# A change to a kernel

A Trainium2 kernel in raw Bass. Each change is traced through the code before it is run; then its result is given, and at the end why.

## The inputs

The reference program's inputs, by name, type and shape:

~~~text
L0_attn_x: float32 [4, 1024, 128]
L0_attn_w_q: float32 [128, 128]
L0_attn_w_k: float32 [128, 128]
L0_attn_w_v: float32 [128, 128]
L0_ffn_wg: float32 [128, 8]
L0_ffn_W: float32 [8, 128, 128]
L0_ffn_b: float32 [8, 128]
L1_attn_Wu: float32 [128, 128]
L1_attn_bu: float32 [128]
L1_attn_Wv: float32 [128, 128]
L1_attn_bv: float32 [128]
L1_attn_W1: float32 [64, 64]
L1_attn_b1: float32 [64]
L1_attn_W2: float32 [64, 64]
L1_attn_b2: float32 [64]
L1_attn_W3: float32 [64, 128]
L1_attn_b3: float32 [128]
L1_attn_Wo: float32 [128, 128]
L1_attn_bo: float32 [128]
L1_ffn_Wg: float32 [128, 8]
L1_ffn_W1: float32 [8, 128, 256]
L1_ffn_b1: float32 [8, 256]
L1_ffn_W2: float32 [8, 256, 128]
L1_ffn_b2: float32 [8, 128]
~~~

## The kernel

This version passes the check below. Parts that the changes do not touch are left out, as marked.

~~~python
from contextlib import ExitStack
import numpy as np
import concourse.bass as bass
from concourse import mybir
F32 = mybir.dt.float32
BF16 = mybir.dt.bfloat16
I32 = mybir.dt.int32
ALU = mybir.AluOpType
ACT = mybir.ActivationFunctionType
X = mybir.AxisListType.X
P = 128
D = 128
B, L = 4, 1024
T = B * L
NT = T // P
J = L // P
E = 8
CAP = T // E
H1 = 256
ROWW = D + 1
SLOTS0 = E * CAP
TILES0 = SLOTS0 // P
UNROLL = 8
HT = NT // 2
# ... lines 25 to 27 left out
FAR = 65536.0
FO = 64
KS = (0, 4, 2, 10, 1, 9, 5, 13)
NC = len(KS)
NFFT = 2 * L
RC = float(np.sqrt(0.5))
TC = float(np.cos(np.pi / 8))
TAU = float(np.tan(np.pi / 8))
HALF = 2
W = (B // HALF) * D
VGW = D + E
SCALE = float(D) ** -0.5
CONST = {}
# ... lines 41 to 48 left out
NCONST = _const_columns()
# ... lines 50 to 72 left out
    iv[0, 1, 0] = (-1.0) ** t
    iv[0, 2, 64:] = 2 * np.cos(th8).T
    iv[0, 3, 64:] = 2 * np.sin(th8).T
    iv[0] /= NFFT
    lay = lambda m: np.ascontiguousarray(m.transpose(2, 0, 1, 3).reshape(P, -1), np.float32)
    return lay(fw), lay(iv)
def rope_tables():
    theta = np.float32(10000.0 ** (-2.0 * (np.arange(D // 2) - 1.0) / D))
    ang = np.arange(L, dtype=np.float32)[:, None] * theta.astype(np.float32)[None, :]
    ang = ang.astype(np.float64)
    co = np.repeat(np.cos(ang), 2, axis=1).T
    si = np.repeat(np.sin(ang), 2, axis=1).T * np.where(np.arange(D) % 2, -1.0, 1.0)[:, None]
    return np.ascontiguousarray(np.stack([co, si], 1).reshape(P, -1), np.float32)
def position_table():
    pos = np.arange(L, dtype=np.float32)[:, None]
    div = np.exp(np.arange(0, FO, 2, dtype=np.float32) * np.float32(-(np.log(np.float32(10000.0)) / np.float32(FO))),
                 dtype=np.float64).astype(np.float32)
    ang = (pos * div.astype(np.float32)).astype(np.float32).astype(np.float64)
    pe = np.zeros((L, FO), np.float32)
    pe[:, 0::2] = np.sin(ang)
    pe[:, 1::2] = np.cos(ang)
    return np.ascontiguousarray(pe.T)
def constants():
    c = np.zeros((P, NCONST), np.float32)
    p = np.arange(P)
    put = lambda name, v: c.__setitem__((slice(None), slice(*CONST[name])), np.broadcast_to(v, (P, CONST[name][1] - CONST[name][0])))
    put("ident", np.eye(P))
    put("before", (p[:, None] < p[None, :]))
    put("mask", np.where(p[None, :] > p[:, None], -1e38, 0.0))
    e = np.arange(E)
    put("rank", E - e)
    put("e_cap", e * CAP)
    put("carry", np.tile(np.arange(NT) > 0, E))
    put("carry_half", np.tile(np.arange(HT) > 0, E))
    t = np.arange(L, dtype=np.float32).reshape(J, P).T
    put("decay", 0.5 * np.exp(np.float32(-0.01) * t))
    put("minus_half", -0.5)
    put("tile_no", np.arange(TILES1H))
    token = np.arange(T).reshape(NT, P).T
    c = c.view(np.int32)
    for name, v in (("token", token), ("token2", 2 * token), ("token2b", 2 * token + 1)):
        c[:, slice(*CONST[name])] = v
    return c.view(np.float32)
R0_REL, R0_OH, R0_CUM = 2, 6, 11
R1_AT, R1_STEPS = 15, 30
R1_REL, R1_M2, R1_OH, R1_CUM = 2, 7, 12, 18
def routing_step(h, step):
    return R1_AT + R1_STEPS * h + step
RAD_F = 22
N_L1W = E + 4
FILT_RADIX_AT, FILT_DFT_AT = 3, 6
SPLIT_AT = 9
GATES_AT = (24, 25, 29)
NORM_AT = {23: [(0, 0), (0, 1)], 24: [(1, 0), (1, 1)], 27: [(2, 0)], 28: [(2, 1)]}
COUNTS_AT = 27
PARTS = (slice(0, 96), slice(32, 64), slice(64, 96), slice(64, 96))
MOE0_FROM = 8
GROUP = CAP // P
ADD_BEFORE_MAX = {22: (4, 8), 23: (12, 16), 25: (20, 24), 29: (24, 28), 31: (28, 30)}
ADD_BEHIND_ROW = {21: (0, 4), 22: (8, 12), 24: (16, 20)}
ROUTING_BEFORE_MAX = {26: 6, 28: 8}
ROUTING_BEHIND_ROW = {26: 6, 27: 10, 28: R1_STEPS}
W_RING = 6
RING_PAIRS = W_RING // 2
W_COLS = H1 + 2 + 3 * D
B1_AT, W2_AT, B2_AT = H1, H1 + 2, H1 + 2 + 2 * D
PAIRS1 = TILES1 // 2
RING = (16, 15)
LAYER_TURNS = 16 * TILES0 // RING[0]
def turn(l, n):
    return 16 * (n // RING[l] + 1) + l * LAYER_TURNS
def projections_at(n):
    at = {1: [(0, 1)]}
    for b in range(1, B):
        at[J * b - 4] = [(b, 0)]
        at[J * b - 2] = [(b, 1)]
    return at.get(n, [])
def gates_at(n):
    return n in GATES_AT
def expert0_at(n):
    return [n - MOE0_FROM] if 0 <= n - MOE0_FROM < E else []
BV_AT, BU_AT, BO_AT = 0, D, 2 * D
NBIAS = 3 * D
PRELUDE = -3
VU_ORDER = (0, 1, 2, 3, 8, 9, 10, 11, 4, 5, 12, 13, 6, 7, 14, 15)
FORWARD_AT, INVERSE_AT, BACK_AT = (None, 4), (0, 8), (14, 21)
RADIX_FIRST = 10
RADIX_AT = {0: 6, 1: 6, 2: 5, 3: 5, 4: 1, 5: 1, 6: 1, 7: 1}
RADIX_AT.update({r: 5 if r in (8, 9, 10, 14, 15, 16) else 4 for r in range(8, 21)})
SUM_AT, SUM_PIECES = 26, 4
SCATTER_IN_PRELUDE, SCATTER_PIECES = 12, 2
NORM_IN_SCATTER = (4, 12)
FIRST_INV_MATS = {3: (0, 1), 5: (2, 3), 14: (4, 5, 6, 7)}
INV_MATS_AFTER, FW_MATS_AFTER = 24, 16
BACK_A_AFTER = 58
ISSUES_APART = 2
ISSUES_APART_IN_ROUNDS = 2
def conv_at(r):
    if r == PRELUDE:
        vu = [("vu", k) for k in range(len(VU_ORDER))]
        return (vu[:5] + [("t", 2 * B - 2), ("t", 2 * B - 1)] + vu[5:8] + [("g", B - 1)] + vu[8:12] + [("rc", 2)] + vu[12:]
                + [("fw", c) for c in range(NC)])
    if FORWARD_AT[1] <= r < FORWARD_AT[1] + NC // 2:
        return [("fw", NC + 2 * (r - FORWARD_AT[1]) + u) for u in range(2)]
    for h in range(HALF):
        at = INVERSE_AT[h]
        if at <= r < at + NC // 2:
            return [("inv", NC * h + 2 * (r - at) + u) for u in range(2)]
        k = r - BACK_AT[h]
        if 0 <= k <= 4:
            return ([("yt", 4 * h + k)] if k < 4 else []) + ([("wo", 4 * h + k - 1)] if k else [])
    return []
def two_layer_kernel(nc, x_in, cst_in, rope_in, fw_in, iv_in, pe_in, wqk_in, wvg_in, w0_in, b0_in,
                     fsmall_in, wv_in, wu_in, wg1_in, bvuo_in, wo_in,
                      w12_in, out):
    ctx = ExitStack()
    with ctx:
        def sb(name, shape, dt=F32):
            return ctx.enter_context(nc.sbuf_tensor(name, shape, dt))
        def ps(name, shape):
            return ctx.enter_context(nc.psum_tensor(name, shape, F32))
        def sem(name):
            return ctx.enter_context(nc.semaphore(name))
        slots0 = nc.dram_tensor("slots0", (SLOTS0, ROWW), F32, kind="Internal").ap()
        slots1 = nc.dram_tensor("slots1", (SLOTS1, ROWW), F32, kind="Internal").ap()
        moe0 = nc.dram_tensor("moe0", (T, D), F32, kind="Internal").ap()
        moe1 = nc.dram_tensor("moe1", (2 * T, D), F32, kind="Internal").ap()
        xres = sb("xres", [P, NT, D])
        row = sb("row", [P, NT, ROWW])
        xT = sb("xT", [P, T])
        cst = sb("cst", [P, NCONST])
        identb = sb("identb", [P, P], BF16)
        beforeb = sb("beforeb", [P, P], BF16)
        maskb = sb("maskb", [P, P], BF16)
        onesb = sb("onesb", [P, P], BF16)
        w0 = sb("w0", [P, E, D])
        bias = sb("bias", [P, NBIAS])
        biasb = sb("biasb", [P, NBIAS], BF16)
        pickb = sb("pickb", [P, P], BF16)
        w12 = sb("w12", [P, E, W_COLS])
        ring = sb("ring", [P, W_RING * W_COLS])
        wv = sb("wv", [P, D])
        wu = sb("wu", [P, D])
        wg1 = sb("wg1", [P, E])
# ... lines 217 to 254 left out
        WORK = 17408
        work = sb("work", [P, WORK])
        place = [0]
        def part(n, shape=None, **kw):
            a = work[:, place[0]:place[0] + n]
            place[0] += n
            assert place[0] <= WORK
            return a.rearrange(shape, **kw) if shape else a
# ... lines 263 to 302 left out
        S = [ps(f"psS{n}", [P, 2, 512]) for n in range(2)]
        TP = [ps(f"psT{n}", [P, 512]) for n in range(2)]
        O = [ps(f"psO{n}", [P, 512]) for n in range(2)]
        SB = [S[0][:, 0, :], S[0][:, 1, :], S[1][:, 0, :], S[1][:, 1, :]]
        def col(name, shape=None, **kw):
            a = cst[:, CONST[name][0]:CONST[name][1]]
            return a.rearrange(shape, **kw) if shape else a
        def table(k, half=None):
            a = tables[:, k, :, :].rearrange("p e i -> p (e i)")
            return (a if half is None else a[:, 0:E * HT]).rearrange("p (e i) -> p e i", e=E)
        def logits(half=None):
            a = lg[:, :, :].rearrange("p e i -> p (e i)")
            return (a if half is None else a[:, E * HT * half:E * HT * (half + 1)]).rearrange("p (e i) -> p e i", e=E)
        def one_hots(half=None):
            a = ohb[:, :, :].rearrange("p e i -> p (e i)")
            return a if half is None else a[:, 0:E * HT]
        REL, SCORE, EXPL, OH1, OH2, CUM = range(6)
        def ei(a):
            return a[:, :, :].rearrange("p e i -> p i e")
        def flat(a):
            return a[:, :, :].rearrange("p e i -> p (e i)")
        def over_e(a, n=NT):
            return a[:, 0:n].unsqueeze(1).to_broadcast([P, E, n])
        def over_i(name, n=NT):
            return col(name).unsqueeze(2).to_broadcast([P, E, n])
# ... lines 328 to 374 left out
        rope_done = sem("rope_done")
        s_full = sem("s_full")
        max_done = sem("max_done")
        exp_done = sem("exp_done")
        bias_done = sem("bias_done")
        pt_full = sem("pt_full")
        pt_act = sem("pt_act")
        pt_dve = sem("pt_dve")
        o_full = sem("o_full")
        rrec_done = sem("rrec_done")
        o_done = sem("o_done")
        xs_loaded = [sem(f"xs_loaded{m}") for m in range(RING[0])]
        sent_back = [sem(f"sent_back{m}") for m in range(RING[0])]
        e_t = [sem(f"e_t{l}") for l in range(2)]
        e_xT = [sem(f"e_xT{l}") for l in range(2)]
        e_y = [sem(f"e_y{l}") for l in range(2)]
        e_ys = [sem(f"e_ys{l}") for l in range(2)]
        e_w = sem("e_w")
        e_h = sem("e_h")
        e_ha = sem("e_ha")
        y0_loaded = [sem(f"y0_loaded{g}") for g in range(B)]
        y0_used = sem("y0_used")
        uvg_full = sem("uvg_full")
        uv_taken = sem("uv_taken")
        g_full = sem("g_full")
        lg1_done = sem("lg1_done")
        slot1_ready = sem("slot1_ready")
        expert_ready = sem("expert_ready")
        sent1 = [sem(f"sent1_{n}") for n in range(3)]
        ids2_done = sem("ids2_done")
        rad = sem("rad")
        x_full = sem("x_full")
        pmul = sem("pmul")
        x_free = sem("x_free")
        y_ready = sem("y_ready")
        b_full = sem("b_full")
        b_free = sem("b_free")
        conv_done = sem("conv_done")
        yt_full = sem("yt_full")
        yt_free = sem("yt_free")
        wo_full = sem("wo_full")
        wo_done = sem("wo_done")
        back_a_loaded = [sem(f"back_a_loaded{b}") for b in range(2)]
        back_loaded = [sem(f"back_loaded{n}") for n in range(NT // 8)]
        gated2 = sem("gated2")
        sums_a = sem("sums_a")
        out_a = sem("out_a")
        out_ready = sem("out_ready")
        stored = sem("stored")
        issued = sem("issued")
        T_USES, O_USES = [], []
        for n in range(NT):
            T_USES += [("p", n, c) for c in range((n % J + 4) // 4)]
            if n == FILT_RADIX_AT - 1:
                T_USES += [("h", 0), ("h", 1)]
            if n in (FILT_DFT_AT, FILT_DFT_AT + 1):
                T_USES += [("f", 2 * (n - FILT_DFT_AT) + u) for u in range(2)]
            if n:
                O_USES.append(("o", n - 1))
            T_USES += [("x", e) for e in expert0_at(n)]
            O_USES += [("y", e) for e in expert0_at(n - 1)]
            if gates_at(n):
                g = GATES_AT.index(n)
                T_USES += [("t", 2 * g), ("t", 2 * g + 1)]
                O_USES.append(("g", g))
            if n == COUNTS_AT:
                O_USES.append(("c", 1))
        O_USES.append(("o", NT - 1))
        T_AT = {use: u for u, use in enumerate(T_USES)}
        O_AT = {use: u for u, use in enumerate(O_USES)}
        SECOND = [n for n in range(NT) if n % J >= 4]
        def t_bank(*use):
            return TP[T_AT[use] % 2]
        def o_bank(*use):
            return O[O_AT[use] % 2]
        def pt_full_at(n, c):
            return sum(use[0] == "p" for use in T_USES[:T_AT[("p", n, c)] + 1])
        def wait_emptied(eng, uses, u):
            if u < 2:
                return
            kind, n, *c = uses[u - 2]
            if kind == "p":
                eng.wait_ge(*((pt_dve, SECOND.index(n) + 1) if c[0] else (pt_act, n + 1)))
            elif kind == "c":
                eng.wait_ge(rt, routing_step(n - 1, R1_CUM))
            else:
                if kind == "t":
                    n += 2 * B
                if kind == "h":
                    n = 4 * n + 3
                eng.wait_ge({"h": filt_v_done, "x": e_xT[0], "f": fs_free, "t": tr_free, "g": lg1_done, "o": o_done, "y": e_ys[0]}[kind], n + 1)
        C_USES = [use for r in range(PRELUDE, PAIRS1) for use in conv_at(r)]
        C_AT = {use: u for u, use in enumerate(C_USES)}
        def c_bank(*use):
            return SB[C_AT[use] % 4]
        def wait_c_emptied(eng, *use):
            if C_AT[use] < 4:
                return
            kind, n = C_USES[C_AT[use] - 4]
            if kind == "rc":
                eng.wait_ge(rt, routing_step(n - 1, R1_CUM))
            else:
                done = {"vu": uv_taken, "t": tr_free, "g": lg1_done, "fw": x_free, "inv": b_free, "yt": yt_free, "wo": wo_done}
                eng.wait_ge(done[kind], n + 1 + (2 * B if kind == "t" else 0))
        S_USES = [("pr", 0), ("pr", 1), ("s", 0)]
        for n in range(NT):
            for b, h in projections_at(n):
                S_USES += [("pr", 4 * b + 2 * h + u) for u in range(2)]
            if n + 1 < NT:
                S_USES.append(("s", n + 1))
        LAST_S, seen = {}, {}
        for use in S_USES:
            slot = use[1] % 2 if use[0] == "s" else (use[1] + 1) % 2
            LAST_S[use] = seen.get(slot)
            seen[slot] = use
        def wait_sent_back(eng, l, n):
            eng.wait_ge(sent_back[n % RING[l]], turn(l, n))
        def radix_forward(eng, steps, count, v, a, pm_, ej_, uv_):
            tt, stt = eng.tensor_tensor, eng.scalar_tensor_tensor
            def did(ins):
                ins.then_inc(steps, 1)
                count[0] += 1
                return count[0]
            def after(step):
                eng.wait_ge(steps, step)
# ... lines 500 to 571 left out
            def fill_slots(l, dst, n):
                for i in range(0, n, 8):
                    sp.dma_start(dst[i * P:(i + 8) * P, :].rearrange("(i p) w -> p i w", p=P),
                                 xs[:, :, :]).then_inc(slots_filled[l], 16)
# ... lines 576 to 580 left out
            def load_rows(l, src, n):
                m = n % RING[l]
                if n >= RING[l]:
                    wait_sent_back(sp, l, n - RING[l])
                sp.dma_start(row_slots[l][m], src[n * P:(n + 1) * P, :]).then_inc(xs_loaded[m], 16)
# ... lines 586 to 601 left out
            def wait_sent1(h):
                for s, n in zip(sent1, (HT // 2, HT // 2, HT)):
                    sp.wait_ge(s, 16 * n * (h + 1))
            def load_mats(c, src):
                sp.dma_start(mats[:, c, :, :], src[:, c * 4 * P:(c + 1) * 4 * P]).then_inc(mats_loaded[c], 16)
            def inverse_mats(h, c):
                sp.wait_ge(x_full, NC * h + c + 1)
                load_mats(c, iv_in)
# ... lines 610 to 643 left out
        def _(pool):
# ... lines 645 to 650 left out
            pool.tensor_copy(ids, col("token").bitcast(I32)).then_inc(ids_done, 1)
            def inverse_std(k, a=0, n=J):
                g = slice(J * (k % B) + a, J * (k % B) + a + n)
                pool.wait_ge(aggr_done, J * k + a + n)
                pool.tensor_scalar(veps[:, g], mv[:, g, 1], 1e-5, None, ALU.add).then_inc(veps_done, n)
                pool.wait_ge(veps_done, J * k + a + n)
                pool.tensor_tensor(rstd[:, g], veps[:, g], col("minus_half")[:, 0:n], ALU.pow).then_inc(rstd_done, n)
            n_issued = [0]
            def after_issue(apart=ISSUES_APART):
                n_issued[0] += 1
                if n_issued[0] % apart == 0:
                    pool.wait_ge(issued, n_issued[0])
            def dispatch(h, k, i):
                i += HT * h
                pool.indirect_dma_start(slots1[:, :], bass.IndirectOffsetOnAxis(ap=(slot1, slot2)[k][:, i:i + 1], axis=0),
                                        row[:, i, :], None, bounds_check=SLOTS1 - 1, oob_is_err=False,
                                        engine_sem=issued).then_inc(sent1[2 if k else i % HT // 8], 16)
                after_issue(ISSUES_APART_IN_ROUNDS if h else ISSUES_APART)
            def second_ids(h, g):
                at = slice(HT * h + 8 * g, HT * h + 8 * g + 8)
                pool.wait_ge(sent1[g], 16 * HT // 2 * (h + 1))
                pool.tensor_copy(ids[:, at], col("token2b").bitcast(I32)[:, at]).then_inc(ids_done, 1)
            def scatter_rows(dst, slots, bound, done):
                for i in range(NT):
                    pool.indirect_dma_start(dst[:, :], bass.IndirectOffsetOnAxis(ap=slots[:, i:i + 1], axis=0),
                                            row[:, i, :], None, bounds_check=bound, oob_is_err=False,
                                            engine_sem=issued).then_inc(done, 16)
                    after_issue()
            def send_back(l, n, dst, bound):
                m = n % RING[l]
                pool.wait_ge(e_ys[l], n // 2 + 1 if l else n // GROUP + 1)
                pool.wait_ge(xs_loaded[m], turn(l, n))
                pool.indirect_dma_start(
                    dst[:, :], bass.IndirectOffsetOnAxis(ap=row_slots[l][m][:, D:ROWW].bitcast(I32), axis=0),
                    ys[:, n % UNROLL, :], None, bounds_check=bound, oob_is_err=False,
                    engine_sem=issued).then_inc(sent_back[m], 16)
                after_issue(ISSUES_APART_IN_ROUNDS if l else ISSUES_APART)
            n_pool = [0]
            def times_x_plus_x(t):
                for op in (ALU.mult, ALU.add):
                    pool.tensor_tensor(t[0:FO, :], t[0:FO, :], hx[0:FO, :], op).then_inc(f_pool, 1)
                    n_pool[0] += 1
                    if op == ALU.mult:
                        pool.wait_ge(f_pool, n_pool[0])
            def filter_cubic(k):
                pool.wait_ge(f_act, 3 * k + 2)
                times_x_plus_x(ht)
            def filter_gelu(k):
                pool.wait_ge(f_act, 3 * k + 3)
                times_x_plus_x(hg)
            inverse_std(0)
            inverse_std(1)
            filter_cubic(0)
            inverse_std(2)
            inverse_std(3)
            filter_gelu(0)
            filter_cubic(1)
            filter_gelu(1)
            pool.wait_ge(xn_done, NT)
            pool.wait_ge(ids_done, 1)
            pool.wait_ge(slots_filled[0], 16 * TILES0 // 8)
            pool.wait_ge(slot0_ready, 1)
            scatter_rows(slots0, slot0, SLOTS0 - 1, sent0)
            pool.wait_ge(moe0_filled, 16 * NT // 8)
            for k in range(TILES0):
                send_back(0, k, moe0, T - 1)
            pool.wait_ge(sent0, 16 * NT)
            pool.tensor_copy(ids, col("token2").bitcast(I32)).then_inc(ids_done, 1)
            for g in range(B - 1):
                tiles = slice(J * g, J * g + J)
                inverse_std(B + g)
                pool.wait_ge(rstd_done, J * (B + g + 1))
                pool.tensor_tensor(nbias[:, tiles], mv[:, tiles, 0], rstd[:, tiles], ALU.mult).then_inc(neg_done, 1)
                pool.wait_ge(neg_done, g + 1)
                pool.tensor_scalar(nbias[:, tiles], nbias[:, tiles], -1.0, None, ALU.mult).then_inc(nbias_done, 1)
            pool.wait_ge(ids_done, 2)
            pool.wait_ge(xn_done, NT + NT // 2)
            pool.wait_ge(slots_filled[1], 16 * TILES1 // 8)
            pool.wait_ge(slot1_ready, 2)
            for i in range(HT):
                if i in NORM_IN_SCATTER:
                    inverse_std(2 * B - 1, J // 2 * NORM_IN_SCATTER.index(i), J // 2)
                dispatch(0, 0, i)
            for g in range(2):
                second_ids(0, g)
            pool.wait_ge(ids_done, 4)
            for i in range(HT):
                dispatch(0, 1, i)
            second_half = [(0, i) for i in range(HT)] + [(1, i) for i in range(HT)]
            def dispatch_second(j):
                k, i = second_half[j]
                if k and i == 0:
                    for g in range(2):
                        second_ids(1, g)
                    pool.wait_ge(ids_done, 6)
                dispatch(1, k, i)
            pool.wait_ge(xn_done, 2 * NT)
            pool.wait_ge(slot1_ready, 4)
            for j in range(SCATTER_IN_PRELUDE):
                dispatch_second(j)
            for p in range(PAIRS1):
                for n in (2 * p, 2 * p + 1):
                    send_back(1, n, moe1, 2 * T - 1)
                for j in range(SCATTER_PIECES):
                    at = SCATTER_IN_PRELUDE + SCATTER_PIECES * p + j
                    if at < 2 * HT:
                        dispatch_second(at)
        @block.scalar
        def _(act):
            act.dma_start(fw_small[0:FO + 1, :], fsmall_in).then_inc(filt_loaded, 16)
            act.dma_start(pe_sb[0:FO, :], pe_in).then_inc(filt_loaded, 16)
            act.wait_ge(cst_loaded, 16)
            for o, name in ((identb, "ident"), (beforeb, "before"), (maskb, "mask")):
                act.activation(o[:, :], col(name), ACT.Copy).then_inc(casts_done, 1)
            def take_transposes(k0):
                for u in range(2):
                    act.wait_ge(tr_full, k0 + u + 1)
                    act.activation(xT[:, 512 * ((k0 + u) % 8):512 * ((k0 + u) % 8) + 512], TP[u][:, :],
                                   ACT.Copy).then_inc(tr_free, 1)
            def take_values(g):
                take_transposes(2 * g)
                for u in range(4):
                    n = 4 * g + u
                    i = 2 * n
                    act.wait_ge(vg_full, n + 1)
                    pv = O[n % 2][:, 0:2 * VGW].rearrange("p (i w) -> p i w", w=VGW)
                    act.activation(vsb[:, i:i + 2, :], pv[:, :, 0:D], ACT.Copy)
                    act.activation(lg[:, :, i:i + 2].rearrange("p e i -> p i e"), pv[:, :, D:VGW],
                                   ACT.Copy).then_inc(vg_free, 1)
            def filter_layer(k):
                act.wait_ge(f_full, k + 1)
                act.activation(hx[0:FO, :], S[k][0:FO, :, :].rearrange("p a m -> p (a m)"), ACT.Identity,
                               bias=(f1b, f2b)[k], scale=(1.0, 0.5)[k]).then_inc(f_act, 1)
                act.wait_ge(f_act, 3 * k + 1)
                act.activation(ht[0:FO, :], hx[0:FO, :], ACT.Square, scale=float(np.sqrt(0.044715))).then_inc(f_act, 1)
            def filter_tanh(k):
                act.wait_ge(f_pool, 4 * k + 2)
                act.activation(hg[0:FO, :], ht[0:FO, :], ACT.Tanh, scale=float(np.sqrt(2 / np.pi))).then_inc(f_act, 1)
            act.wait_ge(filt_loaded, 32)
            filter_layer(0)
# ... lines 791 to 797 left out
            def filter_values():
                act.wait_ge(f_full, 3)
                for j in range(J):
                    act.activation(filt_v[:, j, :], t_bank("h", j // 4)[:, (j % 4) * D:(j % 4) * D + D], ACT.Copy,
                                   scale=col("decay")[:, j:j + 1]).then_inc(filt_v_done, 1)
            def filter_spectrum(u):
                act.wait_ge(fs_full, u + 1)
                act.activation(hspec[:, 2 * u:2 * u + 2, :, :].rearrange("p c a d -> p (c a d)"),
                               t_bank("f", u)[:, :], ACT.Copy).then_inc(fs_free, 1)
            def filter_class0():
                act.wait_ge(fs_free, 4)
# ... lines 809 to 812 left out
                act.activation(hspec0[0:1, 1, :, :], hspec0[0:1, 1, :, :], ACT.Copy, scale=0.0).then_inc(hspec_done, 1)
                act.activation(hspec0[0:1, 0, 1, :], hspec[0:1, 0, 1, :], ACT.Copy).then_inc(hspec_done, 1)
            def split_bias(k):
                act.wait_ge(bias_loaded, 16)
                if k:
                    act.wait_ge(split_sub, k)
                act.activation(biasb[PARTS[k], :], bias[PARTS[k], :], ACT.Copy).then_inc(split_done, 1)
            def exp_rows(n):
                i = n % J
                act.wait_ge(bias_done, n + 1)
                if n >= 2:
                    act.wait_ge(pt_full, pt_full_at(n - 2, (i - 2) % J // 4))
                act.activation(prob[n % 2][:, 0:(i + 1) * P],
                               S[n % 2][:, :, :].rearrange("p a m -> p (a m)")[:, 0:(i + 1) * P], ACT.Exp,
                               bias=negmax[:, n:n + 1], scale=SCALE,
                               accum_out=rsum[:, n:n + 1]).then_inc(exp_done, 1)
            def take_pt(n):
                act.wait_ge(pt_full, pt_full_at(n, 0))
                if n >= 2:
                    act.wait_ge(o_full, n - 1)
                k = min(4, n % J + 1)
                act.activation(pT[n % 2][:, 0:k, :].rearrange("p j q -> p (j q)"), t_bank("p", n, 0)[:, 0:k * P],
                               ACT.Copy).then_inc(pt_act, 1)
            def norm_rows(g, part):
                act.wait_ge(nbias_done, g + 1)
                for i in range(J * g + 4 * part, J * g + 4 * part + 4):
                    act.activation(row[:, i, 0:D], xres[:, i, :], ACT.Identity, bias=nbias[:, i:i + 1],
                                   scale=rstd[:, i:i + 1]).then_inc(xn_done, 1)
            def take_transposed(u, bank):
                act.wait_ge(tr_full, 2 * B + u + 1)
                act.activation(xT[:, 512 * u:512 * u + 512], bank[:, :], ACT.Copy).then_inc(tr_free, 1)
            def take_gates(g, bank):
                act.wait_ge(g_full, g + 1)
                act.activation(ei(logits(g // 2))[:, J * (g % 2):J * (g % 2) + J, :],
                               bank[:, 0:J * E].rearrange("p (i e) -> p i e", e=E), ACT.Copy).then_inc(lg1_done, 1)
            def routing_exp(h):
                act.wait_ge(rt, routing_step(h, R1_REL))
                act.activation(flat(table(EXPL, h)), flat(table(REL, h)), ACT.Exp).then_inc(rt_exp, 1)
            def second_exp(h):
                act.wait_ge(rt, routing_step(h, R1_M2))
                act.activation(em2[:, 0:HT], m2[:, 0:HT], ACT.Exp).then_inc(rt_exp, 1)
            def copy_weights(p):
                act.wait_ge(expert_ready, 1 + 2 * p // TILES1H)
                if p >= RING_PAIRS:
                    act.wait_ge(e_ys[1], p - RING_PAIRS + 1)
                for t in range(2):
                    n = 2 * p + t
                    e = act.value_load(expert[0:1, n:n + 1], min_val=0, max_val=E - 1)
                    act.activation(pair_w[p % RING_PAIRS][:, t, :],
                                   w12[:, bass.ds(e, 1), :].rearrange("p e h -> p (e h)"), ACT.Copy).then_inc(e_w, 1)
            exp_rows(0)
            for n in range(NT):
                take_pt(n)
                if n + 1 < NT:
                    exp_rows(n + 1)
                if n == FILT_RADIX_AT - 1:
                    filter_values()
                if n in (FILT_DFT_AT, FILT_DFT_AT + 1):
                    for u in range(2):
                        filter_spectrum(2 * (n - FILT_DFT_AT) + u)
                if n == FILT_DFT_AT + 2:
                    filter_class0()
                if 0 <= n - SPLIT_AT < 2 * len(PARTS) and (n - SPLIT_AT) % 2 == 0:
                    split_bias((n - SPLIT_AT) // 2)
                for g, part in NORM_AT.get(n, []):
                    norm_rows(g, part)
                if gates_at(n):
                    g = GATES_AT.index(n)
                    for u in (2 * g, 2 * g + 1):
                        take_transposed(u, t_bank("t", u))
                    take_gates(g, o_bank("g", g))
                if n == COUNTS_AT - 1:
                    routing_exp(0)
                if n == COUNTS_AT:
                    second_exp(0)
                for e in expert0_at(n):
                    act.wait_ge(e_t[0], e + 1)
                    if e >= 2:
                        act.wait_ge(e_y[0], e - 1)
                    act.activation(xsT0[e % 2], t_bank("x", e)[:, :], ACT.Copy).then_inc(e_xT[0], 1)
            def take_projection(u):
                act.wait_ge(uvg_full, u + 1)
                if u == 8:
                    act.wait_ge(y0_used, NT)
                unit = VU_ORDER[u]
                q = unit % 8
                b, j = divmod(4 * q, J)
                o = vv[b // 2][:, j:j + 4, (b % 2) * D:(b % 2 + 1) * D] if unit < 8 else uu[:, 4 * q:4 * q + 4, :]
                act.activation(o, c_bank("vu", u).rearrange("p (t d) -> p t d", d=D), ACT.Copy).then_inc(uv_taken, 1)
            def take_inverse(v):
                act.wait_ge(b_full, v + 1)
                act.activation(spec[v // NC][:, v % NC, :, :].rearrange("p a w -> p (a w)"),
                               c_bank("inv", v), ACT.Copy).then_inc(b_free, 1)
            def take_y(q):
                act.wait_ge(yt_full, q + 1)
                act.activation(yT[:, 512 * q:512 * q + 512], c_bank("yt", q), ACT.Copy).then_inc(yt_free, 1)
            def take_rows(p):
                act.wait_ge(e_t[1], p + 1)
                if p >= 2:
                    act.wait_ge(e_h, p - 1)
                act.activation(xsT[:, p % 2, :], TP[0][:, 0:2 * P], ACT.Copy).then_inc(e_xT[1], 1)
            def hidden(p):
                act.wait_ge(e_h, p + 1)
                if p:
                    act.wait_ge(e_y[1], p)
                for k in range(4):
                    last = act.activation(hT[:, k, :], TP[1][:, k * P:(k + 1) * P], ACT.Relu,
                                          bias=pair_w[p % RING_PAIRS][:, k // 2, B1_AT + k % 2:B1_AT + k % 2 + 1])
                last.then_inc(e_ha, 1)
            act.wait_ge(y0_used, (B - 1) * J)
            for r in range(PRELUDE, PAIRS1):
                if 0 <= r + 2 < PAIRS1:
                    copy_weights(r + 2)
                for kind, k in conv_at(r):
                    if kind == "vu":
                        take_projection(k)
                    if kind == "t":
                        take_transposed(k, c_bank("t", k))
                    if kind == "g":
                        take_gates(k, c_bank("g", k))
                        routing_exp(1)
                    if kind == "rc":
# ... lines 935 to 951 left out
        def _(pe):
            def mm(o, lhsT, rhs, start=True, stop=True):
                return pe.matmul(o, lhsT, rhs, start=start, stop=stop)
# ... lines 955 to 974 left out
            def routing_counts(k, bank):
                half = k - 1 if k else None
                pe.wait_ge(rt, routing_step(half, R1_OH) if k else R0_OH)
                n = E * (HT if k else NT)
                mm(bank[:, 0:n], beforeb[:, :], one_hots(half))
                mm(bank[:, n:2 * n], onesb[:, :], one_hots(half)).then_inc(rt_mm, 1)
            def filter_layer(k):
                if k:
                    pe.wait_ge(f_pool, 4 * k)
                if k < 2:
                    for h in range(2):
                        r = (pe_sb[0:FO, :], hg[0:FO, :])[k][:, 512 * h:512 * h + 512]
                        last = mm(S[k][0:FO, h, :], (f1w, f2w)[k], r)
                else:
                    pe.wait_ge(twos_done, 1)
                    for j in range(J):
                        if j % 4 == 0:
                            wait_emptied(pe, T_USES, T_AT[("h", j // 4)])
                        last = mm(t_bank("h", j // 4)[:, (j % 4) * P:(j % 4) * P + P], hg[0:FO + 1, j * P:(j + 1) * P], f3w)
                last.then_inc(f_full, 1)
            def dft(o, a, c, s):
                for n in range(2):
                    mm(o[n], mats[:, c, 2 * n, :], a[:, 0, :], stop=False)
                    last = mm(o[n], mats[:, c, 2 * n + 1, :], a[:, 1, :], start=False)
                last.then_inc(s, 1) if s else None
            def filter_spectrum(u):
                pe.wait_ge(fw_loaded, 16)
                pe.wait_ge(rad_f, RAD_F)
                wait_emptied(pe, T_USES, T_AT[("f", u)])
                for c in (2 * u, 2 * u + 1):
                    o = t_bank("f", u)[:, 256 * (c % 2):256 * (c % 2) + 256].rearrange("p (a w) -> p a w", a=2)
                    dft([o[:, 0, :], o[:, 1, :]], filt_spec[:, c, :, :], c, fs_full if c % 2 else None)
            def project(b, h):
                for u in (2 * h, 2 * h + 1):
                    n = 4 * b + u
                    slot = S[(n + 1) % 2]
                    wait_scores_bank(("pr", n))
                    for a in range(2):
                        last = mm(slot[:, a, :], wqk[:, 2 * (u % 2) + a, :],
                                  xT[:, b * L + 512 * (u // 2):b * L + 512 * (u // 2) + 512])
                    last.then_inc(pr_full, 1)
            def scores(n):
                b, i = n // J, n % J
                wait_scores_bank(("s", n))
                pe.wait_ge(rope_done, 4 * b + (2 if i < 4 else 4))
                q = qk[b % 2][:, 0, i * P:(i + 1) * P]
                for c in range((i + 4) // 4):
                    w = min(512, (i + 1) * P - 512 * c)
                    diagonal = c == i // 4
                    last = mm(S[n % 2][:, c, 0:w], q, qk[b % 2][:, 1, 512 * c:512 * c + w], stop=not diagonal)
                    if diagonal:
                        last = mm(S[n % 2][:, c, w - P:w], identb[:, :], maskb[:, :], start=False)
                last.then_inc(s_full, 1)
            def wait_scores_bank(use):
                before = LAST_S[use]
                if before is not None:
                    kind, n = before
                    pe.wait_ge(*((rope_mul, 2 * n + 2) if kind == "pr" else (exp_done, n + 1)))
            def transpose_probs(n):
                i = n % J
                pe.wait_ge(exp_done, n + 1)
                for c in range((i + 4) // 4):
                    wait_emptied(pe, T_USES, T_AT[("p", n, c)])
                    for j in range(4 * c, min(4 * c + 4, i + 1)):
                        last = pe.transpose(t_bank("p", n, c)[:, (j - 4 * c) * P:(j - 4 * c + 1) * P],
                                            prob[n % 2][:, j * P:(j + 1) * P], ident)
                    last.then_inc(pt_full, 1)
            def weigh_values(n):
# ... lines 1043 to 1045 left out
                for j in range(i + 1):
                    if j == 4:
                        pe.wait_ge(pt_dve, SECOND.index(n) + 1)
                    last = mm(o_bank("o", n)[:, 0:D], pT[n % 2][:, j, :], vsb[:, b * J + j, :], start=j == 0, stop=j == i)
                last.then_inc(o_full, 1)
            def transpose_norms(u, bank):
                for q in range(4):
                    pe.wait_ge(xn_done, NT + 4 * u + q + 1)
                    last = pe.transpose(bank[:, q * P:(q + 1) * P], row[:, 4 * u + q, 0:D], ident)
                last.then_inc(tr_full, 1)
            def gates(g, bank):
                pe.wait_ge(l1_w_loaded, 16 * N_L1W)
                for i in range(J * g, J * g + J):
                    pe.wait_ge(tr_free, 2 * B + i // 4 + 1)
                    last = mm(bank[:, (i % J) * E:(i % J) * E + E], xT[:, i * P:(i + 1) * P], wg1[:, :])
                last.then_inc(g_full, 1)
            def expert0_rows(e):
                wait_emptied(pe, T_USES, T_AT[("x", e)])
                for t in range(GROUP):
                    k = GROUP * e + t
                    pe.wait_ge(xs_loaded[k % RING[0]], turn(0, k))
                    last = pe.transpose(t_bank("x", e)[:, t * P:(t + 1) * P], row_slots[0][k % RING[0]][:, 0:D], ident)
                last.then_inc(e_t[0], 1)
            def expert0_out(e):
                pe.wait_ge(moe0_w_loaded, 32)
                pe.wait_ge(e_xT[0], e + 1)
                wait_emptied(pe, O_USES, O_AT[("y", e)])
                for t in range(GROUP):
                    last = mm(o_bank("y", e)[:, t * D:(t + 1) * D], xsT0[e % 2][:, t * P:(t + 1) * P], w0[:, e, :])
                last.then_inc(e_y[0], 1)
            pe.wait_ge(filt_loaded, 32)
            filter_layer(0)
            pe.wait_ge(cst_loaded, 16)
            pe.wait_ge(w_a_loaded, 16)
            for g in range(B):
                transpose_tokens(g)
                values_and_gates(g)
            pe.wait_ge(casts_done, 3)
            pe.wait_ge(ones_done, 2)
            filter_layer(1)
            pe.wait_ge(vg_free, 16)
            routing_counts(0, O[0])
            pe.wait_ge(rope_loaded, 32)
            pe.wait_ge(f_act, 4)
            project(0, 0)
            pe.wait_ge(rt, R0_CUM)
            scores(0)
            for n in range(NT):
                for b, h in projections_at(n):
                    project(b, h)
                if n + 1 < NT:
                    scores(n + 1)
                transpose_probs(n)
                if n == FILT_RADIX_AT - 1:
                    filter_layer(2)
                if n in (FILT_DFT_AT, FILT_DFT_AT + 1):
                    for u in range(2):
                        filter_spectrum(2 * (n - FILT_DFT_AT) + u)
                if n:
                    weigh_values(n - 1)
                for e in expert0_at(n):
                    expert0_rows(e)
                for e in expert0_at(n - 1):
                    expert0_out(e)
                if gates_at(n):
                    g = GATES_AT.index(n)
                    for u in (2 * g, 2 * g + 1):
                        wait_emptied(pe, T_USES, T_AT[("t", u)])
                        transpose_norms(u, t_bank("t", u))
                    wait_emptied(pe, O_USES, O_AT[("g", g)])
                    gates(g, o_bank("g", g))
                if n == COUNTS_AT:
                    wait_emptied(pe, O_USES, O_AT[("c", 1)])
                    routing_counts(1, o_bank("c", 1))
            weigh_values(NT - 1)
            def project_vu(u):
                wait_c_emptied(pe, "vu", u)
                unit = VU_ORDER[u]
                o = c_bank("vu", u)
                for t in range(4):
                    i = 4 * (unit % 8) + t
                    mm(o[:, t * D:(t + 1) * D], pickb[0:96, :], biasb[0:96, (BV_AT, BU_AT)[unit // 8]:(BV_AT, BU_AT)[unit // 8] + D],
                       stop=False)
                    last = mm(o[:, t * D:(t + 1) * D], xT[:, i * P:(i + 1) * P], (wv, wu)[unit // 8][:, :], start=False)
                last.then_inc(uvg_full, 1)
            pe.wait_ge(exp_done, NT)
            pe.wait_ge(split_done, len(PARTS))
            pe.wait_ge(pick_done, 4)
            def forward(u):
                if u % NC == 0:
                    pe.wait_ge(rad, RAD_F * (u // NC + 1))
                pe.wait_ge(*((mats_loaded[u % NC], 32) if u >= NC else (fw_loaded, 16)))
                wait_c_emptied(pe, "fw", u)
                o = c_bank("fw", u)
                dft([o[:, 0:W], o[:, W:2 * W]], spec[u // NC][:, u % NC, :, :], u % NC, x_full)
            def inverse(v):
                hf, c = divmod(v, NC)
                pe.wait_ge(y_ready, v + 1)
                pe.wait_ge(mats_loaded[c], (16, 48)[hf])
                wait_c_emptied(pe, "inv", v)
                o = c_bank("inv", v)
                dft([o[:, 0:W], o[:, W:2 * W]], spec[hf][:, c, :, :], c, b_full)
            def transpose_y(q):
                if q % 4 == 0:
                    pe.wait_ge(conv_done, 2 * (q // 4) + 2)
                wait_c_emptied(pe, "yt", q)
                for t in range(4):
                    b, j = divmod(4 * q + t, J)
                    last = pe.transpose(c_bank("yt", q)[:, t * P:(t + 1) * P],
                                        vv[b // 2][:, j, (b % 2) * D:(b % 2 + 1) * D], ident)
                last.then_inc(yt_full, 1)
            def project_y(q):
                pe.wait_ge(yt_free, q + 1)
                wait_c_emptied(pe, "wo", q)
                for t in range(4):
                    i = 4 * q + t
                    o = c_bank("wo", q)[:, t * D:(t + 1) * D]
                    mm(o, pickb[0:96, :], biasb[0:96, BO_AT:BO_AT + D], stop=False)
                    last = mm(o, yT[:, i * P:(i + 1) * P], wo[:, :], start=False)
                last.then_inc(wo_full, 1)
            def expert_rows(p):
# ... lines 1167 to 1223 left out
        def _(dve):
# ... lines 1225 to 1234 left out
            def norm_rows(k, a=0, n=J):
                g = k % B
                dve.wait_ge(rstd_done, J * k + a + n)
                for i in range(J * g + a, J * g + a + n):
                    ts(row[:, i, 0:D], xres[:, i, :], mv[:, i, 0:1], rstd[:, i:i + 1], ALU.subtract,
                       ALU.mult).then_inc(xn_done, 1)
            def norms(k0):
                norm_stats(k0)
                for k in range(k0 + 1, k0 + B):
                    norm_stats(k)
                    norm_rows(k - 1)
                norm_rows(k0 + B - 1)
            n_rt = [0]
            def rstep(ins):
                ins.then_inc(rt, 1)
                n_rt[0] += 1
                yield
                dve.wait_ge(rt, n_rt[0])
            def best_expert(half, n):
                src, rel, score = logits(half), table(REL, half), table(SCORE, half)
                yield from rstep(dve.tensor_reduce(m1[:, 0:n], ei(src), X, ALU.max))
                yield from rstep(tt(rel[:, :, :], src[:, :, :], over_e(m1, n), ALU.subtract))
                yield from rstep(stt(score[:, :, :], rel[:, :, :], 0.0, over_i("rank", n), ALU.is_ge, ALU.mult))
                yield from rstep(dve.tensor_reduce(best[:, 0:n], ei(score), X, ALU.max))
                yield from rstep(tt(table(OH1, half)[:, :, :], score[:, :, :], over_e(best, n), ALU.is_equal))
            def inverse_sum(half, n, gate):
                yield from rstep(dve.tensor_reduce(best[:, 0:n], ei(table(EXPL, half)), X, ALU.add))
                yield from rstep(dve.reciprocal(gate, best[:, 0:n]))
            def earlier_tokens(k, half, n, bank):
                cum, score = flat(table(CUM, half)), flat(table(SCORE, half))
                dve.wait_ge(rt_mm, k + 1)
                before, total = bank[:, 0:E * n], bank[:, E * n:2 * E * n]
                yield from rstep(dve.tensor_tensor_scan(cum, col("carry_half" if k else "carry"), total, 0.0, ALU.mult, ALU.add))
                yield from rstep(tt(score, cum, total, ALU.subtract))
                yield from rstep(tt(score, score, before, ALU.add))
# ... lines 1270 to 1319 left out
            def take(steps, count):
                for _ in range(count):
                    next(steps, None)
            def finish(steps):
                for _ in steps:
                    pass
            n_rad = [0]
            def did(ins):
                ins.then_inc(rad, 1)
                n_rad[0] += 1
                return n_rad[0]
            def after(step):
                dve.wait_ge(rad, step)
# ... lines 1333 to 1412 left out
                def add(n):
                    u = n % 4
                    dve.wait_ge(rope_mul, 2 * (n + 1))
                    o = qk[b % 2][:, u % 2, 512 * (u // 2):512 * (u // 2) + 512]
                    tt(o, o, rtmp[:, n % 2, :], ALU.add).then_inc(rope_done, 1)
# ... lines 1418 to 1436 left out
            def take_pt(n):
                if n not in SECOND:
                    return
                dve.wait_ge(pt_full, pt_full_at(n, 1))
                dve.wait_ge(o_full, n - 1)
                k = n % J + 1 - 4
                dve.tensor_copy(pT[n % 2][:, 4:4 + k, :].rearrange("p j q -> p (j q)"),
                                t_bank("p", n, 1)[:, 0:k * P]).then_inc(pt_dve, 1)
            def attention_row(n):
                dve.wait_ge(o_full, n + 1)
                dve.wait_ge(rrec_done, n + 1)
                stt(xres[:, n, :], o_bank("o", n)[:, 0:D], rrec[:, n:n + 1], xres[:, n, :], ALU.mult,
                    ALU.add).then_inc(o_done, 1)
# ... lines 1450 to 1456 left out
            def add_experts(i):
                g, j = divmod(i, J)
                dve.wait_ge(y0_loaded[g], 16)
                dve.wait_ge(o_done, i + 1)
                stt(xres[:, i, :], y0_groups[g][:, j, :], gate0[:, i:i + 1], xres[:, i, :], ALU.mult, ALU.add).then_inc(y0_used, 1)
            def tile_stats(i):
                dve.wait_ge(y0_used, i + 1)
                dve.bn_stats(stats[:, i, :], xres[:, i, :]).then_inc(stats_done, 1)
            def tile_aggr(i):
                dve.wait_ge(stats_done, NT + i + 1)
                dve.bn_aggr(mv[:, i, :], stats[:, i, :]).then_inc(aggr_done, 1)
            def add_tiles(first, end):
                for stage in (add_experts, tile_stats, tile_aggr):
                    for i in range(first, end):
                        stage(i)
# ... lines 1472 to 1476 left out
            for n in range(NT):
                for b, h in projections_at(n):
                    rotate(b, h)
                if n == FILT_RADIX_AT:
                    dve.wait_ge(filt_v_done, J)
                if n in ADD_BEFORE_MAX:
                    add_tiles(*ADD_BEFORE_MAX[n])
                take(first_routing, ROUTING_BEFORE_MAX.get(n, 0))
                if n + 1 < NT:
                    row_max(n + 1)
# ... lines 1487 to 1498 left out
                for e in expert0_at(n - 1):
                    dve.wait_ge(moe0_w_loaded, 32)
                    expert0_bias(e)
                if n in ADD_BEHIND_ROW:
                    add_tiles(*ADD_BEHIND_ROW[n])
                take(first_routing, ROUTING_BEHIND_ROW.get(n, 0))
                if n == NT - 1:
                    norm_rows(2 * B - 1, 0, J // 2)
# ... lines 1507 to 1554 left out
            def add_y(q):
                dve.wait_ge(wo_full, q + 1)
                r_ = xres[:, 4 * q:4 * q + 4, :]
                tt(r_, c_bank("wo", q).rearrange("p (t d) -> p t d", d=D), r_, ALU.add).then_inc(wo_done, 1)
# ... lines 1559 to 1600 left out
def kernel(**inputs):
# ... lines 1602 to 1635 left out
    for name, v in args.items():
        v = np.ascontiguousarray(v)
        arrays[f"in_{name}"] = v
        aps.append(nc.dram_tensor(f"in_{name}", v.shape, mybir.dt.from_np(v.dtype), kind="ExternalInput").ap())
    aps.append(nc.dram_tensor("out", (B, L, D), F32, kind="ExternalOutput").ap())
# ... lines 1641 to 1643 left out
~~~

## The check

Each version is built for the chip and then run in the instruction-level simulator with its race detector on. The run must end, and the outputs must be finite and agree with the reference within bounds. A version can fail by a data race, a semaphore race, a deadlock, NaN or inf, wrong values, a read of memory that it has not written, or a refusal by the build. The simulator fills memory that was never written with NaN and refuses most reads of bytes that still belong to an earlier tile.

## Change 1, to the kernel above

~~~diff
--- before.py
+++ after.py
@@ -122,16 +122,17 @@
 N_L1W = E + 4
 FILT_RADIX_AT, FILT_DFT_AT = 3, 6
 SPLIT_AT = 9
-GATES_AT = (24, 25, 29)
-NORM_AT = {23: [(0, 0), (0, 1)], 24: [(1, 0), (1, 1)], 27: [(2, 0)], 28: [(2, 1)]}
-COUNTS_AT = 27
+TOKENS_AT = (23, 24, 29)
+GATES_AT = (23, 24, 29)
+NORM_AT = {22: [(0, 0), (0, 1)], 23: [(1, 0), (1, 1)], 28: [(2, 0), (2, 1)]}
+COUNTS_AT = 25
 PARTS = (slice(0, 96), slice(32, 64), slice(64, 96), slice(64, 96))
 MOE0_FROM = 8
 GROUP = CAP // P
-ADD_BEFORE_MAX = {22: (4, 8), 23: (12, 16), 25: (20, 24), 29: (24, 28), 31: (28, 30)}
-ADD_BEHIND_ROW = {21: (0, 4), 22: (8, 12), 24: (16, 20)}
-ROUTING_BEFORE_MAX = {26: 6, 28: 8}
-ROUTING_BEHIND_ROW = {26: 6, 27: 10, 28: R1_STEPS}
+ADD_BEFORE_MAX = {22: (8, 16), 27: (20, 24), 29: (24, 28), 31: (28, 30)}
+ADD_BEHIND_ROW = {21: (0, 8), 26: (16, 20)}
+ROUTING_BEFORE_MAX = {26: R1_STEPS}
+ROUTING_BEHIND_ROW = {24: 12, 25: 10}
 W_RING = 6
 RING_PAIRS = W_RING // 2
 W_COLS = H1 + 2 + 3 * D
@@ -160,8 +161,8 @@
 RADIX_AT = {0: 6, 1: 6, 2: 5, 3: 5, 4: 1, 5: 1, 6: 1, 7: 1}
 RADIX_AT.update({r: 5 if r in (8, 9, 10, 14, 15, 16) else 4 for r in range(8, 21)})
 SUM_AT, SUM_PIECES = 26, 4
-SCATTER_IN_PRELUDE, SCATTER_PIECES = 12, 2
-NORM_IN_SCATTER = (4, 12)
+SCATTER_IN_PRELUDE, SCATTER_PIECES = 20, 2
+NORM_IN_SCATTER = (6, 14, 24)
 FIRST_INV_MATS = {3: (0, 1), 5: (2, 3), 14: (4, 5, 6, 7)}
 INV_MATS_AFTER, FW_MATS_AFTER = 24, 16
 BACK_A_AFTER = 58
@@ -424,6 +425,8 @@
         issued = sem("issued")
         T_USES, O_USES = [], []
         for n in range(NT):
+            if n in TOKENS_AT:
+                T_USES += [("t", 2 * TOKENS_AT.index(n) + u) for u in range(2)]
             T_USES += [("p", n, c) for c in range((n % J + 4) // 4)]
             if n == FILT_RADIX_AT - 1:
                 T_USES += [("h", 0), ("h", 1)]
@@ -435,7 +438,6 @@
             O_USES += [("y", e) for e in expert0_at(n - 1)]
             if gates_at(n):
                 g = GATES_AT.index(n)
-                T_USES += [("t", 2 * g), ("t", 2 * g + 1)]
                 O_USES.append(("g", g))
             if n == COUNTS_AT:
                 O_USES.append(("c", 1))
@@ -716,25 +718,32 @@
                 send_back(0, k, moe0, T - 1)
             pool.wait_ge(sent0, 16 * NT)
             pool.tensor_copy(ids, col("token2").bitcast(I32)).then_inc(ids_done, 1)
-            for g in range(B - 1):
+            def second_norm(g):
                 tiles = slice(J * g, J * g + J)
                 inverse_std(B + g)
                 pool.wait_ge(rstd_done, J * (B + g + 1))
                 pool.tensor_tensor(nbias[:, tiles], mv[:, tiles, 0], rstd[:, tiles], ALU.mult).then_inc(neg_done, 1)
                 pool.wait_ge(neg_done, g + 1)
                 pool.tensor_scalar(nbias[:, tiles], nbias[:, tiles], -1.0, None, ALU.mult).then_inc(nbias_done, 1)
+            second_norm(0)
+            second_norm(1)
             pool.wait_ge(ids_done, 2)
             pool.wait_ge(xn_done, NT + NT // 2)
             pool.wait_ge(slots_filled[1], 16 * TILES1 // 8)
             pool.wait_ge(slot1_ready, 2)
+            def norms_in_scatter(j):
+                if j == NORM_IN_SCATTER[0]:
+                    second_norm(2)
+                if j in NORM_IN_SCATTER[1:]:
+                    inverse_std(2 * B - 1, J // 2 * (NORM_IN_SCATTER.index(j) - 1), J // 2)
             for i in range(HT):
-                if i in NORM_IN_SCATTER:
-                    inverse_std(2 * B - 1, J // 2 * NORM_IN_SCATTER.index(i), J // 2)
+                norms_in_scatter(i)
                 dispatch(0, 0, i)
             for g in range(2):
                 second_ids(0, g)
             pool.wait_ge(ids_done, 4)
             for i in range(HT):
+                norms_in_scatter(HT + i)
                 dispatch(0, 1, i)
             second_half = [(0, i) for i in range(HT)] + [(1, i) for i in range(HT)]
             def dispatch_second(j):
@@ -862,6 +871,10 @@
                                    w12[:, bass.ds(e, 1), :].rearrange("p e h -> p (e h)"), ACT.Copy).then_inc(e_w, 1)
             exp_rows(0)
             for n in range(NT):
+                if n in TOKENS_AT:
+                    g = TOKENS_AT.index(n)
+                    for u in (2 * g, 2 * g + 1):
+                        take_transposed(u, t_bank("t", u))
                 take_pt(n)
                 if n + 1 < NT:
                     exp_rows(n + 1)
@@ -878,8 +891,6 @@
                     norm_rows(g, part)
                 if gates_at(n):
                     g = GATES_AT.index(n)
-                    for u in (2 * g, 2 * g + 1):
-                        take_transposed(u, t_bank("t", u))
                     take_gates(g, o_bank("g", g))
                 if n == COUNTS_AT - 1:
                     routing_exp(0)
@@ -1095,6 +1106,11 @@
                     project(b, h)
                 if n + 1 < NT:
                     scores(n + 1)
+                if n in TOKENS_AT:
+                    g = TOKENS_AT.index(n)
+                    for u in (2 * g, 2 * g + 1):
+                        wait_emptied(pe, T_USES, T_AT[("t", u)])
+                        transpose_norms(u, t_bank("t", u))
                 transpose_probs(n)
                 if n == FILT_RADIX_AT - 1:
                     filter_layer(2)
@@ -1109,9 +1125,6 @@
                     expert0_out(e)
                 if gates_at(n):
                     g = GATES_AT.index(n)
-                    for u in (2 * g, 2 * g + 1):
-                        wait_emptied(pe, T_USES, T_AT[("t", u)])
-                        transpose_norms(u, t_bank("t", u))
                     wait_emptied(pe, O_USES, O_AT[("g", g)])
                     gates(g, o_bank("g", g))
                 if n == COUNTS_AT:
~~~

### Trace

**Step 1. Hunks in order.**
- Constants: adds `TOKENS_AT = (23, 24, 29)`; `GATES_AT` (24,25,29)→(23,24,29); `NORM_AT` a round earlier for groups 0 and 1, group 2 whole at 28; `COUNTS_AT` 27→25; new tables of DVE adds and routing steps.
- `SCATTER_IN_PRELUDE` 12→20; `NORM_IN_SCATTER` (4,12)→(6,14,24).
- `T_USES`: the ("t", …) uses go before ("p", n, …) at n in `TOKENS_AT` (banks TP[0..1]); they leave the gates block.
- Pool: `second_norm(g)` for g=0,1 before the scatter, g=2 at j=6 inside it; `inverse_std(7, …)` at j=14 and j=24. Semaphores neg_done, nbias_done, rstd_done, veps_done.
- ACT: `take_transposed` moves before `take_pt(n)`.
- PE: `transpose_norms` moves before `transpose_probs(n)`.

**Step 2. TP order.** Are list order and issue order equal? The list at n=23 is t0, t1, p23_0, p23_1; PE issues `scores(24)`, t0, t1, then the probabilities. t0 waits for use p22_0, `pt_act` ≥ 23. t1 waits for p22_1, `pt_dve` of row 22. p23_0 waits for t0, `tr_free` ≥ 9. At n=24 the list is t2, t3, p24_0: t2 waits pt_act ≥ 24, t3 waits pt_dve of row 23, p24_0 waits tr_free ≥ 11. ACT takes t before pt in the same order. At n=29, t4 and t5 follow p28_0 and p28_1. Orders match at all three places.

**Step 3. Do the transposes have their rows?** At n=23 PE waits `xn_done` 33..40. ACT raises these at n=22, after `nbias_done` ≥ 1. Pool's `second_norm(0)` needs `aggr_done` ≥ 40, from DVE `ADD_BEHIND_ROW[21] = (0, 8)`. Group 1 needs aggr_done 48, from (8,16) before the max at 22; ACT normalises it at n=23, PE reads it at 24. No cycle shows: DVE's work at 21 and 22 needs only earlier rows.
The xT columns written by t0..t3 are 0..2047; the last `project(3, 1)`, at n=22, reads from 3584 up. Disjoint.

**Step 4. O banks.** Uses run o21, o22, g0, o23, g1, o24, c, o25, o26. g0 waits `o_done` ≥ 22; g1 waits `lg1_done` ≥ 1; c waits lg1_done ≥ 2. For o26 the preceding use of its bank is c, whose emptying is rt ≥ 15+18 = 33; the wait itself is in omitted lines of `weigh_values`. Steps 13..22 are issued behind row 25, before PE weighs row 26 at n=27. No cycle.

**Step 5. Routing steps.** Behind 24: steps 1..12; behind 25: 13..22; before 26: the rest. ACT `routing_exp(0)` at n=24 waits rt ≥ 17 and `second_exp(0)` at n=25 waits rt ≥ 22; both values are issued behind 24. `routing_counts(1)` at PE n=25 waits rt ≥ 27, also issued behind 24. The gates needed for this half are produced at n=23 and 24 without waiting on those steps. Which steps wait for rt_exp and rt_mm is in `routing1`, left out. The spacing equals the former 26/27/28 shifted by two.

**Step 6. second_norm(2) inside the scatter.** It now follows `slot1_ready` ≥ 2, xn_done ≥ 48 and slots_filled[1]. ACT needs nbias_done 3 at n=28; DVE drains the routing before row 26's max. aggr_done ≥ 56 comes from (16,20) behind 26 and (20,24) before 27. So it can progress. At j=14, aggr_done ≥ 60 comes from (24,28) before 29. DVE at n=31 waits rstd_done ≥ 60, supplied by j=14. At j=24, aggr_done ≥ 64 needs tiles 28..31, partly in omitted lines; nothing printed makes them wait for j=24. The counts run 56, 60, 64 in order.

**Step 7. SCATTER_IN_PRELUDE = 20.** `second_half` holds 32 entries; j=0..15 are k=0, j=16..31 are k=1. Formerly j=0..11 ran in the prelude, and j=16 ran at p=2 (12 + 2·2), behind `send_back(1, 0, …)` to `send_back(1, 5, …)`. Now j=16..19, that is `dispatch(1, 1, 0..3)`, are issued before any layer-1 send_back. Coverage holds: 20 + 2·6 = 32.

**Step 8. Semaphores of these dispatches.** `.then_inc(sent1[2 if k else i % HT // 8], 16)`: all k=1 dispatches, of both halves, raise sent1[2]. First half: 16 of them, 256 in total. SP's `wait_sent1(0)` waits sent1[0] ≥ 128, sent1[1] ≥ 128, sent1[2] ≥ 256. Can second-half increments reach sent1[2] before the first half's 256 are all in?
Pool's waits between `dispatch(0, 1, 15)` and `dispatch(1, 1, 0)`: xn_done ≥ 64, slot1_ready ≥ 4, `issued` counts, then `second_ids(1, g)` with sent1[0] and sent1[1] ≥ 256, and ids_done ≥ 6. None names sent1[2]. `issued` tells of issue, not landing.

**Step 9. Is another order available?** For sent1[0] and sent1[1], `second_ids(0, g)` waits 128 before the second half starts, so those are closed. For sent1[2] the old order came through SP: load after wait_sent1(0), the experts, e_ys[1], then `send_back(1, 0)` before j=16. That chain no longer precedes j=16..19. The Trainium skill's DMA page says that DMAs on one queue are not ordered in completion, and that two DMAs in flight sharing one semaphore let a wait pass early on the later one's engine completions. So the wait for 256 can be met by, say, 240-odd from the first half plus part of `dispatch(1, 1, 0)`, and SP may then load slots1 rows not yet landed. slot1_ready ≥ 4 comes from DVE routing of the second half, fed by gates and counts; nothing printed ties it to SP's wait on sent1[2]. SP's call sites of `wait_sent1` are left out, but its h=0 threshold is printed.

**Step 10. Other effects of the larger prelude.** `second_ids(1, g)` waits only for Pool's own k=0 dispatches, all issued at j=0..15, so there is no deadlock. Its ids write follows sent1[g] ≥ 256, which covers the k=0 reads of those rows.

**Step 11. Weighing.** The moved transposes, gates and routing close on printed waits, except for parts inside omitted functions. The fault found is sent1[2]: first-half and second-half increments are unordered against SP's wait for 256. It is a property of the order, not of one schedule, so a race detector should report it; the stale slots1 read would be its consequence. The forecast is a semaphore race.

Verdict before the run: it fails with a semaphore race (chance of passing: 12 in 100).

### Result

The version passed the check.

## Why change 1 passed

A near version deadlocked:

~~~text
DeadlockException: Deadlock detected!
simulate(): machine quiescent with 60 timeline(s) still parked — deadlock:
  core 0 I-177: parked on SemWait { wait: SyncWait { sync_type: semaphore, id: 227, ant_name: Some("x_full"), wait_mode: sem_ge_imm, wait_value: Some(1), wait_reg: None }, receive_overhead_ns: 0 }
  core 0 I-1843: parked on SemWait { wait: SyncWait { sync_type: semaphore, id: 134, ant_name: Some("tr_full"), wait_mode: sem_ge_imm, wait_value: Some(16), wait_reg: None }, receive_overhead_ns: 8 }
[cut]
~~~

From that version to this one:

~~~diff
--- before.py
+++ after.py
@@ -732,9 +732,11 @@
             pool.wait_ge(slots_filled[1], 16 * TILES1 // 8)
             pool.wait_ge(slot1_ready, 2)
+            def norms_in_scatter(j):
+                if j == NORM_IN_SCATTER[0]:
+                    second_norm(2)
+                if j in NORM_IN_SCATTER[1:]:
+                    inverse_std(2 * B - 1, J // 2 * (NORM_IN_SCATTER.index(j) - 1), J // 2)
             for i in range(HT):
-                if i == NORM_IN_SCATTER[0]:
-                    second_norm(2)
-                if i in NORM_IN_SCATTER[1:]:
-                    inverse_std(2 * B - 1, J // 2 * (NORM_IN_SCATTER.index(i) - 1), J // 2)
+                norms_in_scatter(i)
                 dispatch(0, 0, i)
             for g in range(2):
@@ -742,4 +744,5 @@
             pool.wait_ge(ids_done, 4)
             for i in range(HT):
+                norms_in_scatter(HT + i)
                 dispatch(0, 1, i)
             second_half = [(0, i) for i in range(HT)] + [(1, i) for i in range(HT)]
~~~

`NORM_IN_SCATTER` is now `(6, 14, 24)`, while each first-half scatter loop runs `i` only over 0..15. The last entry is reached only through `norms_in_scatter(HT + i)`: at `i = 8` of the `dispatch(0, 1, i)` loop, j is 24 and `inverse_std(7, 4, 4)` raises `rstd_done` from 60 to 64.

The near version compared the entries with `i` in the first loop alone, so 24 never matched and the count stayed at 60. Row tiles 28..31 need `dve.wait_ge(rstd_done, J * k + a + n)`, which is 64. PE's `transpose_norms(7)` needs `xn_done` 61..64. ACT's `take_transposed(7)` waits `tr_full` ≥ 2·4 + 7 + 1 = 16, exactly the second parked wait. Since u=7 holds the last four tiles, the message fits that cause. The `x_full` ≥ 1 wait is likely downstream, as the forward transforms follow "t" 7 in `conv_at(PRELUDE)`. Pool would likely park at `xn_done` ≥ 64 too; the cut message does not show it.

The rule comes from the code: an index list must lie within the range of the loop that consumes it. The added call makes that range 0..31.

On a chip. No chip run of this version is shown, and a pass in the simulator leaves that open.

The trace in hindsight. Step 9 went wrong. It took the old chain through SP as the only tie between first-half and second-half increments of `sent1[2]`. Before j=16, `second_ids(1, g)` waits `sent1[g]` ≥ 256 for g=0 and 1, so all `dispatch(1, 0, i)` have completed. Those were issued after `dispatch(0, 1, 15)`. The Trainium skill's DMA page says that SWDGE posts +1 from all 16 engines, each a strongly ordered write landing after every earlier write of that engine. So the first half's 256 are in before `dispatch(1, 1, 0)` is issued; the passing version does not have the named race. Step 8 listed these very waits and dismissed them for not naming `sent1[2]`.

Step 6 asserted "At j=24" without running the loops: it never asked whether `for i in range(HT)` reaches 24, nor quoted `norms_in_scatter(HT + i)`. Its remark that nothing printed makes tiles 28..31 wait for j=24 concerns their statistics, and it holds. What it left out are the consumers: the wait in `norm_rows` comes to `rstd_done` ≥ 64 for tiles 28..31 (that call is in omitted lines), and `transpose_norms(7, …)` waits `xn_done` 61..64. Step 6 also misnamed a row: at n=26 the routing is drained before `row_max(n + 1)`, which is row 27's max; nothing in the forecast rests on that.

To carry over. When scheduling indices move past a loop's length, run each index through the loop that consumes it and add up the semaphore total its last waiter needs. Before calling increments on a shared SWDGE semaphore unordered, check whether a wait on a later DMA's full count already covers the earlier ones on every engine.
